# A change to a kernel

A Trainium2 kernel in raw Bass for eight cores. Each change is traced through the code before it is run; then its result is given, and at the end why.

## The inputs

The reference program's inputs, by name, type and shape, before any split over the cores:

~~~text
dense_ctx: float32 [512, 16]
ids: int32 [512, 64]
tbl_0: float32 [12500, 16]
tbl_1: float32 [1000, 16]
tbl_2: float32 [1000, 16]
tbl_3: float32 [125000, 16]
tbl_4: float32 [12500, 16]
tbl_5: float32 [1250, 16]
tbl_6: float32 [12500, 16]
tbl_7: float32 [125000, 16]
tbl_8: float32 [1000, 16]
tbl_9: float32 [1250, 16]
tbl_10: float32 [125000, 16]
tbl_11: float32 [12500, 16]
tbl_12: float32 [1250, 16]
tbl_13: float32 [125000, 16]
tbl_14: float32 [1250, 16]
tbl_15: float32 [1000, 16]
tbl_16: float32 [1250, 16]
tbl_17: float32 [1250, 16]
tbl_18: float32 [12500, 16]
tbl_19: float32 [1000, 16]
tbl_20: float32 [12500, 16]
tbl_21: float32 [12500, 16]
tbl_22: float32 [12500, 16]
tbl_23: float32 [125000, 16]
tbl_24: float32 [1250, 16]
tbl_25: float32 [12500, 16]
tbl_26: float32 [125000, 16]
tbl_27: float32 [1000, 16]
tbl_28: float32 [1250, 16]
tbl_29: float32 [1000, 16]
tbl_30: float32 [125000, 16]
tbl_31: float32 [1250, 16]
tbl_32: float32 [125000, 16]
tbl_33: float32 [12500, 16]
tbl_34: float32 [125000, 16]
tbl_35: float32 [1000, 16]
tbl_36: float32 [1250, 16]
tbl_37: float32 [1000, 16]
tbl_38: float32 [12500, 16]
tbl_39: float32 [12500, 16]
tbl_40: float32 [1250, 16]
tbl_41: float32 [125000, 16]
tbl_42: float32 [125000, 16]
tbl_43: float32 [12500, 16]
tbl_44: float32 [1250, 16]
tbl_45: float32 [1000, 16]
tbl_46: float32 [12500, 16]
tbl_47: float32 [125000, 16]
tbl_48: float32 [12500, 16]
tbl_49: float32 [1000, 16]
tbl_50: float32 [125000, 16]
tbl_51: float32 [12500, 16]
tbl_52: float32 [12500, 16]
tbl_53: float32 [1000, 16]
tbl_54: float32 [12500, 16]
tbl_55: float32 [1250, 16]
tbl_56: float32 [1000, 16]
tbl_57: float32 [1000, 16]
tbl_58: float32 [1000, 16]
tbl_59: float32 [1250, 16]
tbl_60: float32 [12500, 16]
tbl_61: float32 [1250, 16]
tbl_62: float32 [1250, 16]
tbl_63: float32 [1000, 16]
W_top1: float32 [400, 512]
b_top1: float32 [512]
W_top2: float32 [512, 256]
b_top2: float32 [256]
W_top3: float32 [256, 1]
L0_rec_W0: float32 [4096, 128]
L0_rec_W1: float32 [8192, 128]
L0_rec_W2: float32 [8192, 128]
~~~

## The kernel

This version passes the check below. Parts that the changes do not touch are left out, as marked.

~~~python
from contextlib import ExitStack
import numpy as np
import concourse.bass as bass
from concourse import mybir
ALU = mybir.AluOpType
ACT = mybir.ActivationFunctionType
AX = mybir.AxisListType
F32 = mybir.dt.float32
F32R = mybir.dt.float32r
I32 = mybir.dt.int32
CORES = 8
P = 128
B = 512
S = B // CORES
F = 64
D = 16
N = 128
TS = P // D
TILES = S // TS
H1, H2 = 512, 256
BLOCK = 32
GROUPS = [[0], [1], [2, 3], [4, 5], [6, 7]]
NG = len(GROUPS)
GROUP_OF = {t: g for g, tiles in enumerate(GROUPS) for t in tiles}
WIDE = max(len(tiles) for tiles in GROUPS) * P
WIDTH = [len(tiles) * P for tiles in GROUPS]
LOOKUPS = [len(tiles) * TS // 2 for tiles in GROUPS]
LOOKUP0 = [sum(LOOKUPS[:g]) for g in range(NG)]
TURN = 4
NT0 = BLOCK // 2 + 1
WARMUP = 7
TURN_LEAD = 2
TURNED = [1, 2, 3, 4, 8, 12, 16]
ZBUFS = 9
ZHBUFS = 4
SPLIT = [
# ... lines 37 to 42 left out
POOL_PRODUCTS = [[] for _ in GROUPS]
SPLITS = [(g, n) for g in range(NG) for n in SPLIT[g]]
SPLIT_INDEX = {gn: e for e, gn in enumerate(SPLITS)}
Z_INDEX = {}
# ... lines 47 to 49 left out
POOL_Z = [sum(len(POOL_PRODUCTS[h]) for h in range(g)) for g in range(NG + 1)]
DVE_Z = [g * NT0 - POOL_Z[g] for g in range(NG + 1)]
QUAD = 4
QUADS = F // QUAD
SLOTS = TILES * QUADS
YBANKS = 5
TMPS = 4
ROLES = [
# ... lines 58 to 66 left out
ROLE = "".join(ROLES)
FIRST_D = [t * QUADS + ROLES[t].index("D") for t in range(TILES)]
ADD_LAG = 3
CHUNKS = 8
CH = F // CHUNKS
AHEAD = 3
WHOLE_QUADS = 11
EARLY = -1
HIGH_AT = [-1, -1, -1, -1, -1, 0, 7, 9]
LOW_AT = [-1, -1, 0, 3, 1, 6, 9, 11]
HIGH_ORDER = sorted(range(CHUNKS), key=lambda c: HIGH_AT[c])
LOW_ORDER = sorted(range(CHUNKS), key=lambda c: LOW_AT[c])
HIGH0_AFTER = 3
BASE1_AT = 0
PRODUCTS0_AFTER = 7
W0_SUM1_AFTER = 6
def spread(g, head, tail):
    first, last = GROUPS[g - 1][0] * QUADS + head, (GROUPS[g - 1][-1] + 1) * QUADS - tail
    return [first + j * (last - first) // (STEPS - 1) for j in range(STEPS)]
LO_LAG, L0_LAG = 2, 5
STEPS = NT0 + L0_LAG
HEAD = [None, 5, 1, 5, 0]
TAIL = [None, 5, 5, 5, 5]
STEP_SLOT = [None] + [spread(g, HEAD[g], TAIL[g]) for g in range(1, NG)]
POOL_LEAD = 2
POOL_PRODUCTS_AT = {}
# ... lines 93 to 96 left out
HALVES = 5
HALVES_SLOT = [None] + [GROUPS[g][0] * QUADS - HALVES for g in range(1, NG)]
XT_AT = [None, 4, 1, 5, 0]
XT_SLOT = [None] + [GROUPS[g - 1][0] * QUADS + XT_AT[g] for g in range(1, NG)]
FOLD_SLOTS = [7, 8, 9, 10]
H1_SLOT = 11
G_SLOT = 13
BD_SLOT = 12
SH = S // 2
LIN1_BEFORE = 1
H1_BEFORE = 0
L2_FROM = 126
L2_STEP = 5
COLS = P // SH
LOOKUP_FROM = {2: 0, 3: 12, 4: 30}
LOOKUP_SLOT = {}
# ... lines 113 to 115 left out
EARLY_LOOKUPS = [(g, k) for g in range(NG) if g not in LOOKUP_FROM for k in range(LOOKUPS[g])]
def acc_ops():
    ops = [(k, 0, k) for k in range(SLOTS) if ROLE[k] == "D"]
    ops += [(v_slot(k), 1, k) for k in range(SLOTS) if ROLE[k] == "V"]
    return [k for _, _, k in sorted(ops)]
def v_slot(k):
    return min(k + ADD_LAG, (k // QUADS + 1) * QUADS - 1)
ACC_INDEX = {k: e for e, k in enumerate(acc_ops())}
ACT_QUADS = [k for k in range(SLOTS) if ROLE[k] != "D"]
ACT_INDEX = {k: e for e, k in enumerate(ACT_QUADS)}
SECOND = [t * QUADS + ROLES[t].index("P") for t in range(TILES)]
POOL_QUADS = [k for k in range(SLOTS) if ROLE[k] == "P" and k not in SECOND]
CHAIN = {k: sum(m // QUADS == k // QUADS and m < k for m in POOL_QUADS) % 2 for k in POOL_QUADS}
CHAIN_INDEX = {k: sum(m < k and CHAIN[m] == CHAIN[k] for m in POOL_QUADS) for k in POOL_QUADS}
TMP_QUADS = [k for k in range(SLOTS) if ROLE[k] in "PV" and k not in SECOND]
TMP_INDEX = {k: e for e, k in enumerate(TMP_QUADS)}
CHUNKS_AT = {}
# ... lines 133 to 136 left out
W2_SLOT, W2_STEP = 34, 3
def accs_by(t):
    return sum(k < t * QUADS for k in ACC_INDEX)
def adds_by(t, chain):
    return sum(k < t * QUADS and CHAIN[k] == chain for k in POOL_QUADS)
def acts_by(t):
    return sum(k < t * QUADS for k in ACT_QUADS)
def tower(nc, tables, ids, mask, mask2, eye, eye2, eye4, w0a, w0b, w1, w2, dense, wt1, wt1d, bt1, wt2, bt2, wt3, y):
    with ExitStack() as ctx:
        def sb(name, shape, dt=F32):
            return ctx.enter_context(nc.sbuf_tensor(name, shape, dt))
        def psum(name, shape):
            return ctx.enter_context(nc.psum_tensor(name, shape, F32))
        def sem(name):
            return ctx.enter_context(nc.semaphore(name))
# ... lines 152 to 154 left out
        ident = sb("ident", [P, P])
# ... lines 156 to 158 left out
        mask_sb = sb("mask_sb", [P, TS])
        half_mask = sb("half_mask", [P, TS // 2])
# ... lines 161 to 164 left out
        w0 = sb("w0", [P, NT0, N])
# ... lines 166 to 170 left out
        gbuf = sb("gbuf", [P, F, S])
# ... lines 172 to 186 left out
        h1_lo = sb("h1_lo", [P, 2, N], F32R)
# ... lines 188 to 198 left out
        small = psum("small", [P, 512])
        ids_in = sem("ids_in")
        idx_ready = sem("idx_ready")
        lookups_issued = sem("lookups_issued")
        warmup_ready = sem("warmup_ready")
        ones_ready = sem("ones_ready")
        looked_up = [sem(f"looked_up{g}") for g in range(NG)]
        consts_in = sem("consts_in")
        w0_in = [sem("w0_in0"), sem("w0_in1")]
        w0_sum0, w0_sum1 = sem("w0_sum0"), sem("w0_sum1")
        w0_hi_ready = sem("w0_hi_ready")
        w0_lo_ready = sem("w0_lo_ready")
        w1_in = [sem(f"w1_in{c}") for c in range(CHUNKS)]
# ... lines 212 to 221 left out
        z_pool = sem("z_pool")
# ... lines 223 to 233 left out
        h1_hi_ready = sem("h1_hi_ready")
        h1_lo_ready = sem("h1_lo_ready")
        y_ready = sem("y_ready")
        act_quad = sem("act_quad")
        acc_half = sem("acc_half")
        pool_add = [sem("pool_add0"), sem("pool_add1")]
        fold = sem("fold")
        bd_ready = sem("bd_ready")
        g_ready = sem("g_ready")
        g_taken = sem("g_taken")
        l2_ready = sem("l2_ready")
        h2part_ready = sem("h2part_ready")
        h2turned = sem("h2turned")
        h2sum_ready = sem("h2sum_ready")
        lin1 = sem("lin1")
        hid1_act = sem("hid1_act")
# ... lines 250 to 256 left out
        w0b_sb = gbuf[:].rearrange("p i s -> p (i s)")[:, 0:(NT0 - 2) * N].rearrange("p (t n) -> p t n", n=N)
# ... lines 258 to 262 left out
            ((0, 1024, H2), (1024, 1152, P), (1152, 1408, S), (1408, 1536, P), (1536, 1792, N)))
        wt3_sb, hid2 = wt3_sb[:, 0, :], hid2[:, 0, :]
        bt2_sb = z_flat[0:1, 1792:1792 + H2]
        W0_PARTS = [(1, 6), (6, NT0 - 1)]
        l0acc, xt = l0bank[:, 0:WIDE], l0bank[:, WIDE:]
        g_halves = [gx[:, 0:TS // 2 * F], small[:, 512 - TS // 2 * F:]]
        l2_out = [l0bank[:, 0:N], gx[:, 0:N]]
        h2_out, lin2_out, y_out_bank = yq[:, YBANKS - 1, 0:S], small[:, 0:P], gx[0:1, 0:S]
# ... lines 271 to 273 left out
        TOP_LOADED = 16 * len(top_loads)
        block = ctx.enter_context(nc.Block())
        def raw_cols(g, rows):
            k = LOOKUP0[g]
            return raw[rows, k:k + LOOKUPS[g], :].rearrange("p k d -> p (k d)")
        def base_pieces(g):
            half, buf = WIDTH[g] // 2, g % 2
            pieces = []
            for h in range(2):
                cols, r0 = slice(h * half, (h + 1) * half), h * F
                pieces += [(xa[0:F, buf, cols], raw_cols(g, slice(r0, r0 + F))),
                           (xb[0:F, buf, cols], raw_cols(g, slice(r0, r0 + F))),
                           (xa[F:P, buf, cols], raw_cols(g, slice(r0, r0 + F))),
                           (xb[F:F + BLOCK, buf, cols], raw_cols(g, slice(r0 + BLOCK, r0 + F))),
                           (xb[F + BLOCK:P, buf, cols], raw_cols(g, slice(r0, r0 + BLOCK)))]
            return pieces
        def wait_product(engine, g, n):
            if n in POOL_PRODUCTS[g]:
                engine.wait_ge(z_pool, Z_INDEX[g, n] + 1)
            else:
                engine.wait_ge(z_ready, Z_INDEX[g, n] + 1)
        def make_product(engine, nc_engine, g, n, done):
            a, b = (0, TURN) if n == NT0 - 1 else (n // TURN, n % TURN)
            cols, zi = slice(0, WIDTH[g]), g * NT0 + n
            if n > 0 or g > 0:
                engine.wait_ge(turned, g * len(TURNED) + sum(m <= n for m in TURNED))
            if zi >= ZBUFS:
                engine.wait_ge(z_used, zi - ZBUFS + 1)
            in_a = xa_turned[:, a - 1, cols] if a else xa[:, g % 2, cols]
            in_b = xb_turned[:, b - 1, cols] if b else xb[:, g % 2, cols]
            nc_engine.tensor_tensor(z[:, zi % ZBUFS, cols], in_a, in_b, ALU.mult).then_inc(done, 1)
        def wait_base(engine, g):
            if g == 0:
                engine.wait_ge(base_act, 5)
                engine.wait_ge(base_dve, 5)
            elif g == 1:
                engine.wait_ge(base1_act, 10)
            else:
                engine.wait_ge(base_in[g], 16 * 10)
        def every_other_pair(ap, odd):
            return ap.rearrange("p (a b m) n -> p a b (m n)", b=2, m=2)[:, :, odd, :]
        def quads(sl):
            return sl.rearrange("p (m n) -> p m n", n=N)
        @block.sync
        def _(sp):
            sp.dma_start(ids_sb[:], ids).then_inc(ids_in, 16)
            for part, (a, b) in enumerate(W0_PARTS):
                first, last = (0 if part == 0 else a), (b if part == 0 else NT0)
                sp.dma_start(w0[:, first:last, :], w0a[:, first:last, :]).then_inc(w0_in[part], 16)
                sp.dma_start(w0b_sb[:, a - 1:b - 1, :], w0b[:, a - 1:b - 1, :]).then_inc(w0_in[part], 16)
            sp.dma_start(ident[:], eye).then_inc(consts_in, 16)
            sp.dma_start(mask_sb[:], mask).then_inc(consts_in, 16)
            sp.dma_start(half_mask[:], mask2).then_inc(consts_in, 16)
            sp.wait_ge(lookups_issued, 1)
            for c in range(CHUNKS):
                if c >= AHEAD:
                    sp.wait_ge(w1_in[c - AHEAD], 16)
                sp.dma_start(stage[c], w1[:, c * CH:(c + 1) * CH, :]).then_inc(w1_in[c], 16)
            def bring_base(g):
                sp.wait_ge(looked_up[g], 16 * LOOKUPS[g])
                sp.wait_ge(z_ready, DVE_Z[g - 1])
                if POOL_Z[g - 1] > 0:
                    sp.wait_ge(z_pool, POOL_Z[g - 1])
                sp.wait_ge(xt_ready, g - 1)
                for out, in_ in base_pieces(g):
                    sp.dma_start(out, in_).then_inc(base_in[g], 16)
            bring_base(2)
            sp.wait_ge(y_ready, WHOLE_QUADS)
            sp.wait_ge(w1_hi_ready, CHUNKS)
            sp.wait_ge(w1_lo_ready, len(LOW_ORDER))
            bring_base(3)
            for e, c in enumerate(range(0, F, CH)):
                sp.wait_ge(y_ready, W2_SLOT + e * W2_STEP)
                for odd in range(2):
                    sp.dma_start(every_other_pair(w2_sb[:, c:c + CH, :], odd), every_other_pair(w2[:, c:c + CH, :], odd)).then_inc(w2_in, 16)
            bring_base(4)
            sp.wait_ge(z_used, NG * NT0)
            for out, in_ in top_loads:
                sp.dma_start(out, in_).then_inc(top_in, 16)
            sp.wait_ge(y_in_sbuf, 1)
            sp.dma_start(y, y_sb[:]).then_inc(y_out, 16)
            sp.wait_ge(y_out, 16)
        @block.gpsimd
        def _(pool):
            def lookup(g, k):
                col = LOOKUP0[g] + k
                nc.gpsimd.indirect_dma_start(out=raw[:, col, :], out_offset=None, in_=tables,
                                             in_offset=bass.IndirectOffsetOnAxis(ap=idx[:, col:col + 1], axis=0)
                                             ).then_inc(looked_up[g], 16)
            def block_diagonal(t):
                g = GROUP_OF[t]
                pool.wait_ge(xs_ready, g + 1)
                pool.wait_ge(xs_hi_ready, g + 1)
                if t == GROUPS[g][0]:
                    tiles = slice(t, t + len(GROUPS[g]))
                    nc.gpsimd.tensor_tensor(xs_lo[:, tiles, :], xs[:, tiles, :], xs_hi[:, tiles, :].bitcast(F32),
                                            ALU.subtract).then_inc(xs_lo_ready, 1)
                if t >= 2:
                    pool.wait_ge(g_ready, t - 1)
                pool.wait_ge(xs_lo_ready, g + 1)
                for out, in_ in ((bd_hi, xs_hi), (bd_lo, xs_lo)):
                    nc.gpsimd.tensor_tensor(out[:, t % 2], in_[:, t:t + 1, :].bitcast(F32).to_broadcast([P, TS // 2, F]),
                                            half_mask[:].unsqueeze(2).to_broadcast([P, TS // 2, F]), ALU.mult).then_inc(bd_ready, 1)
            def add(k):
                t = k // QUADS
                chain = CHAIN[k]
                pool.wait_ge(act_quad, ACT_INDEX[k] + 1)
                if CHAIN_INDEX[k] > 0:
                    pool.wait_ge(pool_add[chain], 16 * CHAIN_INDEX[k])
                nc.gpsimd.dma_start(acc_p[:, t % 2, chain, :], tmp[:, TMP_INDEX[k] % TMPS, :], accum_op=ALU.add
                                    ).then_inc(pool_add[chain], 16)
            def w0_sum_second():
                a, b = W0_PARTS[1]
                pool.wait_ge(w0_in[1], 32)
                nc.gpsimd.tensor_tensor(w0[:, a:b, :], w0[:, a:b, :], w0b_sb[:, a - 1:b - 1, :], ALU.add).then_inc(w0_sum1, 1)
            pool.wait_ge(ids_in, 16)
            nc.gpsimd.tensor_tensor(idx[:], ids_sb[:, 0:S // 2], ids_sb[:, S // 2:].to_broadcast([P, S // 2]), ALU.add).then_inc(idx_ready, 1)
            pool.wait_ge(idx_ready, 1)
            for n, (g, k) in enumerate(EARLY_LOOKUPS):
                if n == LOOKUPS[0]:
                    nc.gpsimd.memset(y_sb[:], 0.0).then_inc(lookups_issued, 1)
                if n == W0_SUM1_AFTER:
                    w0_sum_second()
                if n == PRODUCTS0_AFTER:
                    for m in POOL_PRODUCTS[0]:
                        if m == POOL_PRODUCTS[0][0]:
                            wait_base(pool, 0)
                        make_product(pool, nc.gpsimd, 0, m, z_pool)
                lookup(g, k)
            pool.wait_ge(consts_in, 16 * 3)
            for s in range(SLOTS):
                if s % QUADS == BD_SLOT:
                    block_diagonal(s // QUADS)
                for g, n in POOL_PRODUCTS_AT.get(s, ()):
                    if n == POOL_PRODUCTS[g][0]:
                        wait_base(pool, g)
                    make_product(pool, nc.gpsimd, g, n, z_pool)
                for g, k in LOOKUP_SLOT.get(s, ()):
                    lookup(g, k)
                if s in CHAIN:
                    add(s)
            for g in range(NG):
                pool.wait_ge(looked_up[g], 16 * LOOKUPS[g])
        @block.scalar
        def _(act):
            def copy(out, in_, done):
                nc.scalar.activation(out, in_, ACT.Copy).then_inc(done, 1)
            def w1_high(c):
                act.wait_ge(w1_in[c], 16)
                copy(w1_hi[:, c * CH * N:(c + 1) * CH * N], stage[c].rearrange("p i n -> p (i n)"), w1_hi_ready)
            def high(g):
                act.wait_ge(z_used, (g + 1) * NT0)
                if g >= 2:
                    act.wait_ge(y_ready, (GROUPS[g - 2][-1] + 1) * QUADS)
                copy(h0_hi[:, g % 2, 0:WIDTH[g]], l0acc[:, 0:WIDTH[g]], h0_hi_ready)
            def x_out(g):
                act.wait_ge(xt_ready, g + 1)
                n = len(GROUPS[g])
                tiles, x = slice(GROUPS[g][0], GROUPS[g][0] + n), xt[:, 0:n * F].rearrange("p (t i) -> p t i", i=F)
                copy(xs[:, tiles, :], x, xs_ready)
                act.wait_ge(xs_ready, g + 1)
                copy(xs_hi[:, tiles, :], xs[:, tiles, :], xs_hi_ready)
            def z_high(g, n):
                i = SPLIT_INDEX[g, n]
                wait_product(act, g, n)
                if i >= ZHBUFS:
                    act.wait_ge(z_used, SPLITS[i - ZHBUFS][0] * NT0 + SPLITS[i - ZHBUFS][1] + 1)
                copy(z_hi[:, i % ZHBUFS, 0:WIDTH[g]], z[:, (g * NT0 + n) % ZBUFS, 0:WIDTH[g]], z_hi_ready)
            def scale(k):
                t, q = k // QUADS, k % QUADS
                if ROLE[k] == "F" or k == SECOND[t]:
                    act.wait_ge(xs_ready, GROUP_OF[t] + 1)
                    if t >= 2:
                        act.wait_ge(fold, 4 * (t - 2) + 2)
                    out = acc_p[:, t % 2, 0 if ROLE[k] == "F" else 1, :]
                else:
                    m = TMP_INDEX[k]
                    if m >= TMPS:
                        before = TMP_QUADS[m - TMPS]
                        if ROLE[before] == "P":
                            act.wait_ge(pool_add[CHAIN[before]], 16 * (CHAIN_INDEX[before] + 1))
                        else:
                            act.wait_ge(acc_half, 2 * ACC_INDEX[before] + 2)
                    out = tmp[:, m % TMPS, :]
                act.wait_ge(y_ready, k + 1)
                for m in range(QUAD):
                    i = q * QUAD + m
                    ins = nc.scalar.activation(out[:, m * N:(m + 1) * N], yq[:, k % YBANKS, m * N:(m + 1) * N], ACT.Copy,
                                               scale=xs[:, t, i:i + 1])
                ins.then_inc(act_quad, 1)
            def g_out(t):
                act.wait_ge(g_ready, t + 1)
                for half in range(2):
                    s0 = t * TS + half * TS // 2
                    copy(gbuf[:, :, s0:s0 + TS // 2].rearrange("p i s -> p s i"), g_halves[half].rearrange("p (s i) -> p s i", i=F),
                         g_taken)
            def h1_high(t):
                act.wait_ge(fold, 4 * t + 4)
                if t >= 2:
                    act.wait_ge(g_ready, t - 1)
                copy(h1_hi[:, t % 2, :], h1[:, t % 2, :], h1_hi_ready)
            act.wait_ge(looked_up[0], 16 * LOOKUPS[0])
            for out, in_ in base_pieces(0)[1::2]:
                copy(out, in_, base_act)
            x_out(0)
            for e, c in enumerate(HIGH_ORDER):
                if e == HIGH0_AFTER:
                    act.wait_ge(z_used, NT0)
                    copy(h0_whole[:], l0acc[:, 0:P], h0_whole_ready)
                    high(0)
                if HIGH_AT[c] == EARLY:
                    w1_high(c)
            for s in range(SLOTS):
# ... lines 487 to 490 left out
                if s == BASE1_AT:
                    act.wait_ge(looked_up[1], 16 * LOOKUPS[1])
                    for out, in_ in base_pieces(1):
                        copy(out, in_, base1_act)
                if s == W0_HI_SLOT:
                    act.wait_ge(w0_sum0, 1)
                    act.wait_ge(w0_sum1, 1)
                    copy(w0_hi[:], w0[:], w0_hi_ready)
                if ROLE[s] != "D":
                    scale(s)
# ... lines 501 to 512 left out
            h1_high(TILES - 1)
            act.wait_ge(l2_ready, 1)
            copy(h2part[:, 0, :], l2_out[0], h2part_ready)
            act.wait_ge(g_ready, TILES)
            copy(h1sum[:], small[:, 0:S], h2sum_ready)
            g_out(TILES - 1)
            act.wait_ge(l2_ready, 2)
            copy(h2part[:, 1, :], l2_out[1], h2part_ready)
            act.wait_ge(top_in, TOP_LOADED)
            for m in range(0, H1 // P, 2):
                act.wait_ge(lin1, m + 1)
                nc.scalar.activation(hid1[:, m, :], yq[:, m, 0:S], ACT.Relu, bias=bt1_sb[:, m:m + 1]).then_inc(hid1_act, 1)
        @block.vector
        def _(dve):
            def w0_sum_first():
                a, b = W0_PARTS[0]
                dve.wait_ge(w0_in[0], 32)
                nc.vector.tensor_tensor(w0[:, a:b, :], w0[:, a:b, :], w0b_sb[:, a - 1:b - 1, :], ALU.add).then_inc(w0_sum0, 1)
            def w1_low(c):
                cols = slice(c * CH * N, (c + 1) * CH * N)
                dve.wait_ge(w1_hi_ready, HIGH_ORDER.index(c) + 1)
                nc.vector.tensor_tensor(w1_lo[:, cols], stage[c].rearrange("p i n -> p (i n)"), w1_hi[:, cols].bitcast(F32),
                                        ALU.subtract).then_inc(w1_lo_ready, 1)
            def turn(g, n):
                cols = slice(0, WIDTH[g])
                if n < TURN:
                    out, in_, by = xb_turned[:, n - 1, cols], xb[:, g % 2, cols], n
                elif n == NT0 - 1:
                    out, in_, by = xb_turned[:, TURN - 1, cols], xb[:, g % 2, cols], n
                else:
                    out, in_, by = xa_turned[:, n // TURN - 1, cols], xa[:, g % 2, cols], -n
                nc.vector.stream_shuffle(out, in_, [(u + by) % BLOCK for u in range(BLOCK)]).then_inc(turned, 1)
            def product(g, n):
                if n == 0:
                    wait_base(dve, g)
                    if g >= 1 and POOL_Z[g] > 0:
                        dve.wait_ge(z_pool, POOL_Z[g])
                    for first in range(1, TURN_LEAD):
                        turn(g, first)
                if n not in POOL_PRODUCTS[g]:
                    make_product(dve, nc.vector, g, n, z_ready)
                if n + TURN_LEAD in TURNED:
                    turn(g, n + TURN_LEAD)
            def z_low(g, n):
                i, cols = SPLIT_INDEX[g, n], slice(0, WIDTH[g])
                dve.wait_ge(z_hi_ready, i + 1)
                nc.vector.tensor_tensor(z_lo[:, i % ZHBUFS, cols], z[:, (g * NT0 + n) % ZBUFS, cols],
                                        z_hi[:, i % ZHBUFS, cols].bitcast(F32), ALU.subtract).then_inc(z_lo_ready, 1)
            def low(g):
                cols = slice(0, WIDTH[g])
                dve.wait_ge(h0_hi_ready, g + 1)
                nc.vector.tensor_tensor(h0_lo[:, g % 2, cols], l0acc[:, cols], h0_hi[:, g % 2, cols].bitcast(F32),
                                        ALU.subtract).then_inc(h0_lo_ready, 1)
                first = GROUPS[g][0] * TS
                nc.vector.tensor_reduce(h0sum[:, first:first + WIDTH[g] // D], l0acc[:, cols].rearrange("p (s d) -> p s d", d=D),
                                        AX.X, ALU.add).then_inc(h0_summed, 1)
            def h1_low(t):
                dve.wait_ge(h1_hi_ready, t + 1)
                nc.vector.tensor_tensor(h1_lo[:, t % 2, :], h1[:, t % 2, :], h1_hi[:, t % 2, :].bitcast(F32),
                                        ALU.subtract).then_inc(h1_lo_ready, 1)
            def accumulate(k):
                t, q = k // QUADS, k % QUADS
                e, acc = ACC_INDEX[k], acc_d[:, t % 2, :]
                dve.wait_ge(y_ready, k + 1)
                if k == FIRST_D[t]:
                    dve.wait_ge(xs_ready, GROUP_OF[t] + 1)
                    if t >= 2:
                        dve.wait_ge(fold, 4 * (t - 1))
                    nc.vector.tensor_tensor(quads(acc), quads(yq[:, k % YBANKS, :]),
                                            xs[:, t, q * QUAD:(q + 1) * QUAD].unsqueeze(2).to_broadcast([P, QUAD, N]),
                                            ALU.mult).then_inc(acc_half, 2)
                    return
                for m in range(QUAD):
                    i, cols = q * QUAD + m, slice(m * N, (m + 1) * N)
                    if m % 2 == 0:
                        dve.wait_ge(acc_half, 2 * e - 1 + m // 2)
                    ins = nc.vector.scalar_tensor_tensor(out=acc[:, cols], in0=yq[:, k % YBANKS, cols], scalar=xs[:, t, i:i + 1],
                                                         in1=acc[:, cols], op0=ALU.mult, op1=ALU.add)
                    if m % 2 == 1:
                        ins.then_inc(acc_half, 1)
            def add(k):
                e, acc = ACC_INDEX[k], acc_d[:, (k // QUADS) % 2, :]
                dve.wait_ge(act_quad, ACT_INDEX[k] + 1)
                dve.wait_ge(acc_half, 2 * e)
                nc.vector.tensor_tensor(acc, acc, tmp[:, TMP_INDEX[k] % TMPS, :], ALU.add).then_inc(acc_half, 2)
            def fold_step(t, step):
                acc = acc_d[:, t % 2, :]
                if step < 2:
                    if step == 0:
                        dve.wait_ge(acc_half, 2 * accs_by(t + 1))
                        dve.wait_ge(act_quad, acts_by(t + 1))
                    else:
                        dve.wait_ge(fold, 4 * t + 1)
                    dve.wait_ge(pool_add[step], 16 * adds_by(t + 1, step))
                    nc.vector.tensor_tensor(acc, acc, acc_p[:, t % 2, step, :], ALU.add).then_inc(fold, 1)
                elif step == 2:
                    dve.wait_ge(fold, 4 * t + 2)
                    nc.vector.tensor_tensor(acc[:, 0:2 * N], acc[:, 0:2 * N], acc[:, 2 * N:4 * N], ALU.add).then_inc(fold, 1)
                else:
                    dve.wait_ge(fold, 4 * t + 3)
                    if t >= 2:
                        dve.wait_ge(g_ready, t - 1)
                    nc.vector.tensor_tensor(h1[:, t % 2, :], acc[:, 0:N], acc[:, N:2 * N], ALU.add).then_inc(fold, 1)
            nc.vector.memset(acc_d[:, 0, :], 0.0).then_inc(warmup_ready, 1)
            nc.vector.memset(ones[:], 1.0).then_inc(ones_ready, 1)
            w0_sum_first()
            dve.wait_ge(looked_up[0], 16 * LOOKUPS[0])
            for out, in_ in base_pieces(0)[0::2]:
                nc.vector.tensor_copy(out, in_).then_inc(base_dve, 1)
            for n in range(NT0):
                product(0, n)
            for c in LOW_ORDER:
                if LOW_AT[c] == EARLY:
                    w1_low(c)
            low(0)
            for s in range(SLOTS):
# ... lines 629 to 632 left out
                if s == W0_LO_SLOT:
                    dve.wait_ge(w0_hi_ready, 1)
                    nc.vector.tensor_tensor(w0_lo[:], w0[:], w0_hi[:].bitcast(F32), ALU.subtract).then_inc(w0_lo_ready, 1)
                if ROLE[s] == "D":
                    accumulate(s)
                for k in range(t * QUADS, s + 1):
                    if ROLE[k] == "V" and v_slot(k) == s:
                        add(k)
                if t >= 1 and q in FOLD_SLOTS:
                    fold_step(t - 1, FOLD_SLOTS.index(q))
                if t >= 1 and q == H1_SLOT + 1:
                    h1_low(t - 1)
                for g in range(1, NG):
                    for j in range(STEPS):
# ... lines 647 to 649 left out
                            z_low(g, j - LO_LAG)
                    if s == HALVES_SLOT[g]:
                        low(g)
            for step in range(4):
                fold_step(TILES - 1, step)
            h1_low(TILES - 1)
            dve.wait_ge(h2turned, 1)
            nc.vector.tensor_copy(h2sum[:], h2_out).then_inc(h2sum_ready, 1)
            dve.wait_ge(top_in, TOP_LOADED)
            for m in range(1, H1 // P, 2):
                dve.wait_ge(lin1, m + 1)
                nc.vector.tensor_scalar(hid1[:, m, :], yq[:, m, 0:S], bt1_sb[:, m:m + 1], 0.0, ALU.add, ALU.max).then_inc(hid1_dve, 1)
            dve.wait_ge(lin2, 1)
            nc.vector.scalar_tensor_tensor(out=hid2, in0=lin2_out, scalar=0.0, in1=wt3_sb, op0=ALU.max, op1=ALU.mult,
                                           accum_out=y_half[:]).then_inc(y_half_ready, 1)
            dve.wait_ge(lin3, 1)
            nc.vector.tensor_copy(y_sb[:], y_out_bank).then_inc(y_in_sbuf, 1)
        @block.tensor
        def _(pe):
            def turn_x(g):
                if g == 1:
                    pe.wait_ge(base1_act, 10)
                elif g > 1:
                    pe.wait_ge(base_in[g], 16 * 10)
                if g > 0:
                    pe.wait_ge(h0_lo_ready, g)
                    pe.wait_ge(h0_summed, g)
                for j in range(len(GROUPS[g])):
                    ins = nc.tensor.transpose(xt[:, j * F:(j + 1) * F], xa[0:F, g % 2, j * P:(j + 1) * P], ident[0:F, 0:F])
                ins.then_inc(xt_ready, 1)
            def contract(g, n):
                zi, out = g * NT0 + n, l0acc[:, 0:WIDTH[g]]
                if n == 0:
                    pe.wait_ge(xs_ready, g + 1)
                first, last = n == 0, n == NT0 - 1
                if n in SPLIT[g]:
                    i = SPLIT_INDEX[g, n]
                    pe.wait_ge(z_lo_ready, i + 1)
                    if i == 0:
                        pe.wait_ge(w0_lo_ready, 1)
                    hi, lo = z_hi[:, i % ZHBUFS, 0:WIDTH[g]], z_lo[:, i % ZHBUFS, 0:WIDTH[g]]
                    nc.tensor.matmul(out, w0_hi[:, n, :], hi, start=first, stop=False)
                    nc.tensor.matmul(out, w0_lo[:, n, :], hi, start=False, stop=False)
                    nc.tensor.matmul(out, w0_hi[:, n, :], lo, start=False, stop=last).then_inc(z_used, 1)
                else:
                    wait_product(pe, g, n)
                    nc.tensor.matmul(out, w0[:, n, :], z[:, zi % ZBUFS, 0:WIDTH[g]], start=first, stop=last).then_inc(z_used, 1)
            def bank_free(k):
                if ROLE[k] == "D":
                    pe.wait_ge(acc_half, 2 * ACC_INDEX[k] + 2)
                else:
                    pe.wait_ge(act_quad, ACT_INDEX[k] + 1)
            def l2_free():
                pe.wait_ge(h0_summed, NG)
                pe.wait_ge(xs_ready, NG)
                pe.wait_ge(w2_in, 32 * CHUNKS)
                pe.wait_ge(g_taken, TILES)
            def quad(k):
                t, q = k // QUADS, k % QUADS
# ... lines 709 to 728 left out
                nc.tensor.matmul(bank, h0_lo[:, g % 2, lhs], w1_hi[:, rhs], start=False, stop=True).then_inc(y_ready, 1)
            def layer2(half, i):
                rows = slice(i % COLS * SH, (i % COLS + 1) * SH)
                ins = nc.tensor.matmul(l2_out[half][rows, :], gbuf[:, i, half * SH:(half + 1) * SH], w2_sb[:, i, :],
                                       start=(i < COLS), stop=(i >= F - COLS))
                if i == F - 1:
                    ins.then_inc(l2_ready, 1)
            def h2_turn(half):
                pe.wait_ge(h2part_ready, half + 1)
                ins = nc.tensor.matmul(h2_out[:, half * SH:(half + 1) * SH], h2part[:, half, :], ident4[:], start=True, stop=True)
                if half == 1:
                    ins.then_inc(h2turned, 1)
            def lin1_h1(m):
                nc.tensor.matmul(yq[:, m, 0:S], wt1_sb[:, 1, m * P:(m + 1) * P], h1sum[:], start=False, stop=False)
            def g_product(t):
                pe.wait_ge(h1_lo_ready, t + 1)
                pe.wait_ge(bd_ready, 2 * (t + 1))
                if t >= 1:
                    pe.wait_ge(g_taken, 2 * t)
                terms = ((h1_hi, bd_hi), (h1_hi, bd_lo), (h1_lo, bd_hi))
                for e, (left, right) in enumerate(terms):
                    for half in range(2):
                        rows = slice(half * P // 2, (half + 1) * P // 2)
                        nc.tensor.matmul(g_halves[half], left[rows, t % 2, :], right[rows, t % 2].rearrange("p s i -> p (s i)"),
                                         start=(e == 0), stop=(e == len(terms) - 1))
                nc.tensor.matmul(small[:, t * TS:(t + 1) * TS], h1[:, t % 2, :], mask_sb[:], start=True, stop=True).then_inc(g_ready, 1)
            pe.wait_ge(warmup_ready, 1)
            for _ in range(WARMUP):
                nc.tensor.matmul(yq[:, 0, :], acc_d[:, 0, 0:P], acc_d[:, 0, :], start=True, stop=True)
            pe.wait_ge(consts_in, 16 * 3)
            pe.wait_ge(base_act, 5)
            pe.wait_ge(base_dve, 5)
            turn_x(0)
            pe.wait_ge(w0_sum0, 1)
            for n in range(NT0):
                if n == W0_PARTS[1][0]:
                    pe.wait_ge(w0_sum1, 1)
                contract(0, n)
            for s in range(SLOTS):
                t, q = s // QUADS, s % QUADS
                quad(s)
# ... lines 770 to 782 left out
                l2_free()
            for i in L2_LATE:
                layer2(0, i)
            pe.wait_ge(top_in, TOP_LOADED)
            pe.wait_ge(h0_summed, NG)
            all_m = range(H1 // P)
            for m in all_m:
                if m == LIN1_BEFORE:
                    g_product(TILES - 1)
                bank_free(SLOTS - 1 - (SLOTS - 1 - m) % YBANKS)
                cols = slice(m * P, (m + 1) * P)
                nc.tensor.matmul(yq[:, m, 0:S], wt1_sb[:, 0, cols], h0sum[:], start=True, stop=False)
                nc.tensor.matmul(yq[:, m, 0:S], wt1d_sb[:, cols], dense_t[:], start=False, stop=False)
            pe.wait_ge(h2sum_ready, 1)
            h2_bank = YBANKS - 1
            bank_free(SLOTS - 1 - (SLOTS - 1 - h2_bank) % YBANKS)
            h2_turn(0)
            for m in range(H1_BEFORE):
                lin1_h1(m)
            pe.wait_ge(g_taken, 2 * TILES)
            for i in range(F):
                layer2(1, i)
            pe.wait_ge(ones_ready, 1)
            for half in range(H2 // P):
                nc.tensor.matmul(lin2_out[half * S:(half + 1) * S, :], ones[:], bt2_sb[:, half * P:(half + 1) * P],
                                 start=True, stop=False)
            for m in range(H1_BEFORE, H1 // P):
                lin1_h1(m)
            h2_turn(1)
            pe.wait_ge(h2sum_ready, 2)
            for m in all_m:
                nc.tensor.matmul(yq[:, m, 0:S], wt1_sb[:, 2, m * P:(m + 1) * P], h2sum[:], start=False, stop=True).then_inc(lin1, 1)
            for n in all_m:
# ... lines 816 to 825 left out
def kernel(**inputs):
# ... lines 827 to 832 left out
    part, tile = np.arange(P)[:, None], np.arange(NT0)[None, :]
# ... lines 834 to 836 left out
    first = BLOCK * np.array([0, 1, 0, 1])[quadrant] + (row - by_a) % BLOCK
    second = BLOCK * np.array([0, 1, 1, 0])[quadrant] + (row + by_b) % BLOCK
    w0 = a["L0_rec_W0"]
    def by_rows(w, rows):
        return np.ascontiguousarray(w.reshape(-1, rows, w.shape[-1]).transpose(1, 0, 2))
    mask = (np.arange(P)[:, None] // D == np.arange(TS)).astype(np.float32)
# ... lines 843 to 855 left out
    for core in range(CORES):
        rows = slice(core * S, (core + 1) * S)
        ids, lookups, s0 = a["ids"][rows], [], 0
# ... lines 859 to 865 left out
    args = [nc.dram_tensor(n, x.shape, mybir.dt.from_np(x.dtype), kind="ExternalInput").ap() for n, x in maps[0].items()]
    args.append(nc.dram_tensor("y_dram", (1, S), F32, kind="ExternalOutput").ap())
# ... lines 868 to 871 left out
~~~

## The check

Each version is built for the chip and then run in the instruction-level simulator with its race detector on. The run must end, and the outputs must be finite and agree with the reference within bounds. A version can fail by a data race, a semaphore race, a deadlock, NaN or inf, wrong values, a read of memory that it has not written, or a refusal by the build. The simulator fills memory that was never written with NaN and refuses most reads of bytes that still belong to an earlier tile. The race detector takes semaphore waits and drains, with what follows from them, as order. Queue order serves between TensorE's matmuls and transposes, except in the row-tile case below; on another engine it does not order a compute instruction's write after an earlier compute instruction's read, whatever the distance. It also counts as data races, when nothing orders them, two engines on one PSUM bank and 32-partition quadrant, reads included; two matmuls from different row tiles of one tiling mode into one bank and quadrant; and two Pool instructions in which different Q7 cores both read or both write the same 16 partitions, the cores being counted from each operand's start partition. A wait on an engine's compute instruction covers its earlier compute instructions. Most reads of SBUF or PSUM bytes last written under another tensor's name are refused, padding included.

## Change 1, to the kernel above

~~~diff
--- before.py
+++ after.py
@@ -28,7 +28,7 @@
 LOOKUP0 = [sum(LOOKUPS[:g]) for g in range(NG)]
 TURN = 4
 NT0 = BLOCK // 2 + 1
-WARMUP = 7
+WARMUP = 9
 TURN_LEAD = 2
 TURNED = [1, 2, 3, 4, 8, 12, 16]
 ZBUFS = 9
@@ -72,14 +72,13 @@
 AHEAD = 3
 WHOLE_QUADS = 11
 EARLY = -1
-HIGH_AT = [-1, -1, -1, -1, -1, 0, 7, 9]
-LOW_AT = [-1, -1, 0, 3, 1, 6, 9, 11]
+HIGH_AT = [-1, 0, 1, 3, 4, 6, 8, 9]
+LOW_AT = [1, 3, 13, 15, 17, 7, 9, 11]
 HIGH_ORDER = sorted(range(CHUNKS), key=lambda c: HIGH_AT[c])
 LOW_ORDER = sorted(range(CHUNKS), key=lambda c: LOW_AT[c])
-HIGH0_AFTER = 3
+HIGH0_AFTER = 1
 BASE1_AT = 0
-PRODUCTS0_AFTER = 7
-W0_SUM1_AFTER = 6
+W0_SUM_AT = 8
 def spread(g, head, tail):
     first, last = GROUPS[g - 1][0] * QUADS + head, (GROUPS[g - 1][-1] + 1) * QUADS - tail
     return [first + j * (last - first) // (STEPS - 1) for j in range(STEPS)]
@@ -103,8 +102,8 @@
 G_SLOT = 13
 BD_SLOT = 12
 SH = S // 2
-LIN1_BEFORE = 1
-H1_BEFORE = 0
+LIN1_BEFORE = 2
+EARLY_FOLD = SLOTS - 2
 L2_FROM = 126
 L2_STEP = 5
 COLS = P // SH
@@ -119,7 +118,8 @@
     ops += [(v_slot(k), 1, k) for k in range(SLOTS) if ROLE[k] == "V"]
     return [k for _, _, k in sorted(ops)]
 def v_slot(k):
-    return min(k + ADD_LAG, (k // QUADS + 1) * QUADS - 1)
+    t = k // QUADS
+    return min(k + (ADD_LAG if t < TILES - 1 else 1), (t + 1) * QUADS - 1)
 ACC_INDEX = {k: e for e, k in enumerate(acc_ops())}
 ACT_QUADS = [k for k in range(SLOTS) if ROLE[k] != "D"]
 ACT_INDEX = {k: e for e, k in enumerate(ACT_QUADS)}
@@ -203,9 +203,10 @@
         warmup_ready = sem("warmup_ready")
         ones_ready = sem("ones_ready")
         looked_up = [sem(f"looked_up{g}") for g in range(NG)]
-        consts_in = sem("consts_in")
-        w0_in = [sem("w0_in0"), sem("w0_in1")]
-        w0_sum0, w0_sum1 = sem("w0_sum0"), sem("w0_sum1")
+        ident_in = sem("ident_in")
+        masks_in = sem("masks_in")
+        w0_in = [sem("w0_in0"), sem("w0_in1"), sem("w0_in2")]
+        w0_sum = [sem("w0_sum0"), sem("w0_sum1"), sem("w0_sum2")]
         w0_hi_ready = sem("w0_hi_ready")
         w0_lo_ready = sem("w0_lo_ready")
         w1_in = [sem(f"w1_in{c}") for c in range(CHUNKS)]
@@ -241,6 +242,7 @@
         bd_ready = sem("bd_ready")
         g_ready = sem("g_ready")
         g_taken = sem("g_taken")
+        g_taken_last = sem("g_taken_last")
         l2_ready = sem("l2_ready")
         h2part_ready = sem("h2part_ready")
         h2turned = sem("h2turned")
@@ -263,7 +265,7 @@
             ((0, 1024, H2), (1024, 1152, P), (1152, 1408, S), (1408, 1536, P), (1536, 1792, N)))
         wt3_sb, hid2 = wt3_sb[:, 0, :], hid2[:, 0, :]
         bt2_sb = z_flat[0:1, 1792:1792 + H2]
-        W0_PARTS = [(1, 6), (6, NT0 - 1)]
+        W0_PARTS = [(1, 6), (6, 11), (11, NT0 - 1)]
         l0acc, xt = l0bank[:, 0:WIDE], l0bank[:, WIDE:]
         g_halves = [gx[:, 0:TS // 2 * F], small[:, 512 - TS // 2 * F:]]
         l2_out = [l0bank[:, 0:N], gx[:, 0:N]]
@@ -318,17 +320,20 @@
         def _(sp):
             sp.dma_start(ids_sb[:], ids).then_inc(ids_in, 16)
             for part, (a, b) in enumerate(W0_PARTS):
-                first, last = (0 if part == 0 else a), (b if part == 0 else NT0)
+                if part == 2:
+                    sp.wait_ge(lookups_issued, 1)
+                first, last = (0 if part == 0 else a), (NT0 if b == NT0 - 1 else b)
                 sp.dma_start(w0[:, first:last, :], w0a[:, first:last, :]).then_inc(w0_in[part], 16)
                 sp.dma_start(w0b_sb[:, a - 1:b - 1, :], w0b[:, a - 1:b - 1, :]).then_inc(w0_in[part], 16)
-            sp.dma_start(ident[:], eye).then_inc(consts_in, 16)
-            sp.dma_start(mask_sb[:], mask).then_inc(consts_in, 16)
-            sp.dma_start(half_mask[:], mask2).then_inc(consts_in, 16)
-            sp.wait_ge(lookups_issued, 1)
+                if part == 0:
+                    sp.dma_start(ident[:], eye).then_inc(ident_in, 16)
             for c in range(CHUNKS):
                 if c >= AHEAD:
                     sp.wait_ge(w1_in[c - AHEAD], 16)
                 sp.dma_start(stage[c], w1[:, c * CH:(c + 1) * CH, :]).then_inc(w1_in[c], 16)
+                if c == 0:
+                    sp.dma_start(mask_sb[:], mask).then_inc(masks_in, 16)
+                    sp.dma_start(half_mask[:], mask2).then_inc(masks_in, 16)
             def bring_base(g):
                 sp.wait_ge(looked_up[g], 16 * LOOKUPS[g])
                 sp.wait_ge(z_ready, DVE_Z[g - 1])
@@ -382,25 +387,14 @@
                     pool.wait_ge(pool_add[chain], 16 * CHAIN_INDEX[k])
                 nc.gpsimd.dma_start(acc_p[:, t % 2, chain, :], tmp[:, TMP_INDEX[k] % TMPS, :], accum_op=ALU.add
                                     ).then_inc(pool_add[chain], 16)
-            def w0_sum_second():
-                a, b = W0_PARTS[1]
-                pool.wait_ge(w0_in[1], 32)
-                nc.gpsimd.tensor_tensor(w0[:, a:b, :], w0[:, a:b, :], w0b_sb[:, a - 1:b - 1, :], ALU.add).then_inc(w0_sum1, 1)
             pool.wait_ge(ids_in, 16)
             nc.gpsimd.tensor_tensor(idx[:], ids_sb[:, 0:S // 2], ids_sb[:, S // 2:].to_broadcast([P, S // 2]), ALU.add).then_inc(idx_ready, 1)
             pool.wait_ge(idx_ready, 1)
             for n, (g, k) in enumerate(EARLY_LOOKUPS):
                 if n == LOOKUPS[0]:
                     nc.gpsimd.memset(y_sb[:], 0.0).then_inc(lookups_issued, 1)
-                if n == W0_SUM1_AFTER:
-                    w0_sum_second()
-                if n == PRODUCTS0_AFTER:
-                    for m in POOL_PRODUCTS[0]:
-                        if m == POOL_PRODUCTS[0][0]:
-                            wait_base(pool, 0)
-                        make_product(pool, nc.gpsimd, 0, m, z_pool)
                 lookup(g, k)
-            pool.wait_ge(consts_in, 16 * 3)
+            pool.wait_ge(masks_in, 16 * 2)
             for s in range(SLOTS):
                 if s % QUADS == BD_SLOT:
                     block_diagonal(s // QUADS)
@@ -463,7 +457,7 @@
                 ins.then_inc(act_quad, 1)
             def g_out(t):
                 act.wait_ge(g_ready, t + 1)
-                for half in range(2):
+                for half in range(2 if t < TILES - 1 else 1):
                     s0 = t * TS + half * TS // 2
                     copy(gbuf[:, :, s0:s0 + TS // 2].rearrange("p i s -> p s i"), g_halves[half].rearrange("p (s i) -> p s i", i=F),
                          g_taken)
@@ -493,8 +487,8 @@
                     for out, in_ in base_pieces(1):
                         copy(out, in_, base1_act)
                 if s == W0_HI_SLOT:
-                    act.wait_ge(w0_sum0, 1)
-                    act.wait_ge(w0_sum1, 1)
+                    for part in range(len(W0_PARTS)):
+                        act.wait_ge(w0_sum[part], 1)
                     copy(w0_hi[:], w0[:], w0_hi_ready)
                 if ROLE[s] != "D":
                     scale(s)
@@ -513,9 +507,9 @@
             h1_high(TILES - 1)
             act.wait_ge(l2_ready, 1)
             copy(h2part[:, 0, :], l2_out[0], h2part_ready)
-            act.wait_ge(g_ready, TILES)
+            g_out(TILES - 1)
+            act.wait_ge(g_taken_last, 1)
             copy(h1sum[:], small[:, 0:S], h2sum_ready)
-            g_out(TILES - 1)
             act.wait_ge(l2_ready, 2)
             copy(h2part[:, 1, :], l2_out[1], h2part_ready)
             act.wait_ge(top_in, TOP_LOADED)
@@ -524,10 +518,10 @@
                 nc.scalar.activation(hid1[:, m, :], yq[:, m, 0:S], ACT.Relu, bias=bt1_sb[:, m:m + 1]).then_inc(hid1_act, 1)
         @block.vector
         def _(dve):
-            def w0_sum_first():
-                a, b = W0_PARTS[0]
-                dve.wait_ge(w0_in[0], 32)
-                nc.vector.tensor_tensor(w0[:, a:b, :], w0[:, a:b, :], w0b_sb[:, a - 1:b - 1, :], ALU.add).then_inc(w0_sum0, 1)
+            def w0_add(part):
+                a, b = W0_PARTS[part]
+                dve.wait_ge(w0_in[part], 32)
+                nc.vector.tensor_tensor(w0[:, a:b, :], w0[:, a:b, :], w0b_sb[:, a - 1:b - 1, :], ALU.add).then_inc(w0_sum[part], 1)
             def w1_low(c):
                 cols = slice(c * CH * N, (c + 1) * CH * N)
                 dve.wait_ge(w1_hi_ready, HIGH_ORDER.index(c) + 1)
@@ -574,6 +568,8 @@
                 t, q = k // QUADS, k % QUADS
                 e, acc = ACC_INDEX[k], acc_d[:, t % 2, :]
                 dve.wait_ge(y_ready, k + 1)
+                if k == SLOTS - 1:
+                    dve.wait_ge(fold, 4 * t + 1)
                 if k == FIRST_D[t]:
                     dve.wait_ge(xs_ready, GROUP_OF[t] + 1)
                     if t >= 2:
@@ -598,11 +594,14 @@
             def fold_step(t, step):
                 acc = acc_d[:, t % 2, :]
                 if step < 2:
+                    last = t == TILES - 1
                     if step == 0:
-                        dve.wait_ge(acc_half, 2 * accs_by(t + 1))
+                        dve.wait_ge(acc_half, 2 * (accs_by(t + 1) - last))
                         dve.wait_ge(act_quad, acts_by(t + 1))
                     else:
                         dve.wait_ge(fold, 4 * t + 1)
+                        if last:
+                            dve.wait_ge(acc_half, 2 * accs_by(t + 1))
                     dve.wait_ge(pool_add[step], 16 * adds_by(t + 1, step))
                     nc.vector.tensor_tensor(acc, acc, acc_p[:, t % 2, step, :], ALU.add).then_inc(fold, 1)
                 elif step == 2:
@@ -615,11 +614,14 @@
                     nc.vector.tensor_tensor(h1[:, t % 2, :], acc[:, 0:N], acc[:, N:2 * N], ALU.add).then_inc(fold, 1)
             nc.vector.memset(acc_d[:, 0, :], 0.0).then_inc(warmup_ready, 1)
             nc.vector.memset(ones[:], 1.0).then_inc(ones_ready, 1)
-            w0_sum_first()
+            w0_add(0)
+            w0_add(1)
             dve.wait_ge(looked_up[0], 16 * LOOKUPS[0])
             for out, in_ in base_pieces(0)[0::2]:
                 nc.vector.tensor_copy(out, in_).then_inc(base_dve, 1)
             for n in range(NT0):
+                if n == W0_SUM_AT:
+                    w0_add(2)
                 product(0, n)
             for c in LOW_ORDER:
                 if LOW_AT[c] == EARLY:
@@ -640,6 +642,8 @@
                         add(k)
                 if t >= 1 and q in FOLD_SLOTS:
                     fold_step(t - 1, FOLD_SLOTS.index(q))
+                if s == EARLY_FOLD:
+                    fold_step(TILES - 1, 0)
                 if t >= 1 and q == H1_SLOT + 1:
                     h1_low(t - 1)
                 for g in range(1, NG):
@@ -650,9 +654,13 @@
                             z_low(g, j - LO_LAG)
                     if s == HALVES_SLOT[g]:
                         low(g)
-            for step in range(4):
+            for step in range(1, 4):
                 fold_step(TILES - 1, step)
             h1_low(TILES - 1)
+            dve.wait_ge(g_ready, TILES)
+            s0 = S - TS // 2
+            nc.vector.tensor_copy(gbuf[:, :, s0:S].rearrange("p i s -> p s i"), g_halves[1].rearrange("p (s i) -> p s i", i=F)
+                                  ).then_inc(g_taken_last, 1)
             dve.wait_ge(h2turned, 1)
             nc.vector.tensor_copy(h2sum[:], h2_out).then_inc(h2sum_ready, 1)
             dve.wait_ge(top_in, TOP_LOADED)
@@ -741,12 +749,14 @@
             def lin1_h1(m):
                 nc.tensor.matmul(yq[:, m, 0:S], wt1_sb[:, 1, m * P:(m + 1) * P], h1sum[:], start=False, stop=False)
             def g_product(t):
-                pe.wait_ge(h1_lo_ready, t + 1)
+                pe.wait_ge(h1_hi_ready, t + 1)
                 pe.wait_ge(bd_ready, 2 * (t + 1))
                 if t >= 1:
                     pe.wait_ge(g_taken, 2 * t)
                 terms = ((h1_hi, bd_hi), (h1_hi, bd_lo), (h1_lo, bd_hi))
                 for e, (left, right) in enumerate(terms):
+                    if left is h1_lo:
+                        pe.wait_ge(h1_lo_ready, t + 1)
                     for half in range(2):
                         rows = slice(half * P // 2, (half + 1) * P // 2)
                         nc.tensor.matmul(g_halves[half], left[rows, t % 2, :], right[rows, t % 2].rearrange("p s i -> p (s i)"),
@@ -755,14 +765,14 @@
             pe.wait_ge(warmup_ready, 1)
             for _ in range(WARMUP):
                 nc.tensor.matmul(yq[:, 0, :], acc_d[:, 0, 0:P], acc_d[:, 0, :], start=True, stop=True)
-            pe.wait_ge(consts_in, 16 * 3)
+            pe.wait_ge(ident_in, 16)
             pe.wait_ge(base_act, 5)
             pe.wait_ge(base_dve, 5)
             turn_x(0)
-            pe.wait_ge(w0_sum0, 1)
             for n in range(NT0):
-                if n == W0_PARTS[1][0]:
-                    pe.wait_ge(w0_sum1, 1)
+                for part, (a, b) in enumerate(W0_PARTS):
+                    if n == (0 if part == 0 else a):
+                        pe.wait_ge(w0_sum[part], 1)
                 contract(0, n)
             for s in range(SLOTS):
                 t, q = s // QUADS, s % QUADS
@@ -783,31 +793,33 @@
                 l2_free()
             for i in L2_LATE:
                 layer2(0, i)
+            g_product(TILES - 1)
             pe.wait_ge(top_in, TOP_LOADED)
             pe.wait_ge(h0_summed, NG)
             all_m = range(H1 // P)
-            for m in all_m:
-                if m == LIN1_BEFORE:
-                    g_product(TILES - 1)
+            def lin1_first(m):
                 bank_free(SLOTS - 1 - (SLOTS - 1 - m) % YBANKS)
                 cols = slice(m * P, (m + 1) * P)
                 nc.tensor.matmul(yq[:, m, 0:S], wt1_sb[:, 0, cols], h0sum[:], start=True, stop=False)
                 nc.tensor.matmul(yq[:, m, 0:S], wt1d_sb[:, cols], dense_t[:], start=False, stop=False)
-            pe.wait_ge(h2sum_ready, 1)
-            h2_bank = YBANKS - 1
-            bank_free(SLOTS - 1 - (SLOTS - 1 - h2_bank) % YBANKS)
-            h2_turn(0)
-            for m in range(H1_BEFORE):
-                lin1_h1(m)
-            pe.wait_ge(g_taken, 2 * TILES)
+            for m in range(LIN1_BEFORE):
+                lin1_first(m)
+            pe.wait_ge(g_taken, 2 * TILES - 1)
+            pe.wait_ge(g_taken_last, 1)
             for i in range(F):
                 layer2(1, i)
+            for m in range(LIN1_BEFORE, H1 // P):
+                lin1_first(m)
+            pe.wait_ge(h2sum_ready, 1)
             pe.wait_ge(ones_ready, 1)
             for half in range(H2 // P):
                 nc.tensor.matmul(lin2_out[half * S:(half + 1) * S, :], ones[:], bt2_sb[:, half * P:(half + 1) * P],
                                  start=True, stop=False)
-            for m in range(H1_BEFORE, H1 // P):
+            for m in all_m:
                 lin1_h1(m)
+            h2_bank = YBANKS - 1
+            bank_free(SLOTS - 1 - (SLOTS - 1 - h2_bank) % YBANKS)
+            h2_turn(0)
             h2_turn(1)
             pe.wait_ge(h2sum_ready, 2)
             for m in all_m:
~~~

### Trace

**Step 1. The diff in order.**
- Constants: `WARMUP` 9; new `HIGH_AT`, `LOW_AT`; `HIGH0_AFTER` 1; `W0_SUM_AT` 8 replaces two Pool constants; `LIN1_BEFORE` 2; `EARLY_FOLD` 126; `v_slot` lag is 1 in tile 7.
- Semaphores: `consts_in` becomes `ident_in` and `masks_in`; `w0_in` and `w0_sum` have three entries; `g_taken_last` is new.
- `W0_PARTS` has three parts; SP issues part 2 after `lookups_issued`, and the masks after `stage[0]`.
- Pool loses its w0 sum and group 0 products.
- ACT: the last `g_out` does half 0 only; `h1sum` moves after it.
- DVE: all w0 sums, an early fold step, and the half 1 copy of tile 7.
- PE: `h1_lo_ready` waited for later, `g_product(7)` earlier, tail reordered.

**Step 2. w0 ranges.** The parts are (1,6), (6,11), (11,16). The w0 loads cover 0:6, 6:11 and 11:17, because `NT0 if b == NT0 - 1` gives 17. The w0b slices are 0:5, 5:10 and 10:15, which fill the 15-tile view. Each part has two DMAs and a wait for 32, the full sum. PE waits for `w0_sum[0]` at n=0, `[1]` at n=6 and `[2]` at n=11. Tile 16 arrived under `w0_in[2]`, so the third wait covers it.

**Step 3. Can part 2 stall DVE and PE in a circle?** `w0_add(2)` runs before product 8. Its DMA needs `lookups_issued`, incremented by Pool at n=4 of 8 early lookups (`LOOKUPS` is 4, 4, 8, 8, 8). Pool's path there is `ids_in`, `idx_ready` and lookups, none dependent on DVE. Products 0 to 7 fit in nine `z` slots. Product 9 waits for `z_used` 1, which needs only `w0_sum[0]`. No cycle. ACT's `w0_hi` copy waits for all three sums before reading.

**Step 4. Removed Pool work.** `POOL_PRODUCTS` starts as empty lists and `DVE_Z` subtracts `POOL_Z`. The lines that fill the index tables are left out, but a nonempty group 0 list would have needed the removed loop. The edit is consistent with an empty one.

**Step 5. Masks and PE.** PE formerly waited for all three constants; now it waits for `ident_in` 16 only. Does `mask_sb` still have an order before `g_product(0)`? Pool waits for `masks_in` 32 before its slot loop, then increments `bd_ready`; PE executes `pe.wait_ge(bd_ready, 2 * (t + 1))` before the mask matmul. That chain carries the mask DMA. `half_mask` is read by Pool itself after the same wait.

**Step 6. w1 chunks.** The high order is 0 to 7, at slots -1, 0, 1, 3, 4, 6, 8, 9. Only chunk 0 is early; e=1 still calls `high(0)`. The low order is 0, 1, 5, 6, 7, 2, 3, 4, at 1, 3, 7, 9, 11, 13, 15, 17. Each low comes at a later slot than its high. A chunk serves two quads of a tile: chunks 5, 6 and 7 are low before quads 11, 12 and 14 at PE's pace, and chunks 2, 3 and 4 at 13, 15 and 17, ahead of slots 20, 22 and 24. The waits in `quad` and the place of `stage` are left out. The visible guard is SP's wait for all high and low chunks before it loads base 3 or `w2_sb`; slot 17 on DVE needs neither.

**Step 7. Early fold.** At slot 126 `fold_step(7, 0)` waits for `2 * (accs_by(8) - 1)`. Is the missing operation the one at slot 127? `accumulate(127)` has the added fold wait, which fits a D role there. With lag 1 a V at 125 or earlier is added by 126. `ROLES` is left out; a V at 126 would be another matter and is not assumed. Folds of tile 6 reach 28 at slots 119 to 122, so step 0 makes 29. `accumulate(127)` waits for 29 (`4 * t + 1`) as well as its own `acc_half` values. Step 1 waits for 29 and the full `acc_half`. Read-modify-write of `acc_d` therefore stays ordered. All ACT scales up to 126 need PE quads up to 126, whose bank releases lie behind earlier DVE work. The tail loop starts at step 1, so no step is repeated.

**Step 8. g_product.** `h1_hi_ready` t+1 follows fold 4t+4, so `h1` and `h1_hi` exist. `h1_lo` is read only in the third term, after its wait. For tile 7, `g_taken` 14 comes from tiles 0 to 6. Layer2(0) writes the l0 bank and precedes `g_product(7)`, so ACT's `l2_ready` 1 can be met without it.

**Step 9. The tail between ACT and DVE.** ACT reads `gx`; DVE reads `small` columns 256:512. The Trainium skill's PSUM page calls two engines on one bank and quadrant a collision even with disjoint columns. ACT's later `h1sum` copy also reads `small`; `act.wait_ge(g_taken_last, 1)` stands before it. Both SBUF writes are disjoint: columns 56:60 by ACT, 60:64 by DVE. DVE's operand shapes are both [128, 4, 64], and reading PSUM into SBUF is legal for VectorE. DVE waits for `g_ready` 8 on the last matmul of `g_product(7)`.

**Step 10. PE tail.** `g_taken` reaches 14+1 = 15 = `2 * TILES - 1`. That and `g_taken_last` cover all `gbuf` writers and the reader of `gx` before layer2(1). During `h1sum`, PE writes `gx` and yq banks only. The lin2 bias into `small` waits for `h2sum_ready` 1, behind the ACT read.

Could DVE supply that first increment? It needs `h2turned`, issued later on PE, so only ACT can. `h2_turn(1)` waits for `h2part_ready` 2, whose chain is layer2(1), `l2_ready` 2, ACT. DVE then copies and gives 2. No circle.

`lin1_first` starts banks 0 to 3 after `bank_free` of quads 125, 126, 127 and 123. Each bank keeps one group, and `lin1_h1` follows all four starts. Bank 4 is checked through quad 124.

**Step 11. Weighing.** No printed line gives a failure. The riskiest new access is DVE's read of `small` beside ACT's `h1sum` read, closed by the `g_taken_last` wait. The remaining doubt is the omitted `ROLES`, `quad` waits and `stage` placement. The forecast is that the version passes.

Verdict before the run: it passes the check (chance of passing: 83 in 100).

### Result

The version passed the check. It also gave the right result on a Trainium2 chip.

## Why change 1 passed

A near version failed with a data race:

~~~text
PsumBankConflict: PSUM bank conflict (core 0): PE WRITE(small) and the earlier Activation READ(small) both use PSUM bank 7, partitions 0-31, and nothing orders them: the earlier instruction is Activation instruction #380 and engine PE is only synchronized with Activation instructions through #379.
Prior Instruction I-1084 : ACT Activation wait:S[g_taken_last]>=1 out=[dt.float32@h1sum_set:[[64, 128], [1, 64]]] in=[dt.float32@small_set:[[512, 128], [1, 64]], 0, 1, 0] func=ActivationFunctionType.Copy  update:S[h2sum_ready]++1
[cut]
~~~

From that version to this one:

~~~diff
--- before.py
+++ after.py
@@ -811,9 +811,9 @@
             for m in range(LIN1_BEFORE, H1 // P):
                 lin1_first(m)
+            pe.wait_ge(h2sum_ready, 1)
             pe.wait_ge(ones_ready, 1)
             for half in range(H2 // P):
                 nc.tensor.matmul(lin2_out[half * S:(half + 1) * S, :], ones[:], bt2_sb[:, half * P:(half + 1) * P],
                                  start=True, stop=False)
-            pe.wait_ge(h2sum_ready, 1)
             for m in all_m:
                 lin1_h1(m)
~~~

The near version broke at the `small` bank in the tail. ACT runs `copy(h1sum[:], small[:, 0:S], h2sum_ready)`; PE later starts the lin2 bias in `lin2_out`, which is `small[:, 0:P]`. In the old kernel `pe.wait_ge(h2sum_ready, 1)` stood ahead of `h2_turn(0)`, layer2(1) and the bias matmuls. The change lets layer2(1) run ahead of that wait and moves `h2_turn(0)` behind the bias, but keeps the wait ahead of the bias.

PE's waits `g_taken` 2 * TILES - 1 = 15 and `g_taken_last` 1 do not cover that read: ACT itself waits for `g_taken_last` before the copy, and the copy increments only `h2sum_ready`.

The near version put the wait after the bias loop. Its message names ACT's I-1084, which waits for `g_taken_last` and updates `h2sum_ready`, against a PE write to `small`, bank 7, partitions 0-31. PE was synchronized only through Activation #379, likely the last `g_out` copy; the read is #380. The PE instruction is cut off, but the bias matmuls are the only PE instructions that the repair puts behind the wait, and they write `small`.

The deciding rule is the check's, and the PSUM page agrees: a write and a read by two engines on one bank and quadrant need an order.

The trace in hindsight. The forecast was right. Step 10 decided it: "The lin2 bias into `small` waits for `h2sum_ready` 1, behind the ACT read", the very line whose place separates the near version. Step 11 named DVE's read beside ACT's `h1sum` read as the riskiest access; that pair is closed by `act.wait_ge(g_taken_last, 1)`, but the near failure was PE's write against ACT's read.

Recounted: banks 0 to 3 wait on quads 125, 126, 127, 123; `g_taken` ends at 15; fold step 0 of tile 7 gives 29.

Steps 4, 6 and 7 rested partly on left-out lines: the Pool lists, `quad` with the `stage` placement, and `ROLES`. The pass settles those doubts for this build.

To carry over. When a kernel's tail is reordered, check for each matmul that opens a reused PSUM bank that PE is already ordered after each other engine's last read of that bank, since a wait on such an engine's earlier instruction does not cover a later read.
